# A change to a kernel

A Trainium2 kernel in raw Bass. Each change is traced through the code before it is run; then its result is given, and at the end why.

## The inputs

From the reference program:

~~~python
kernel_name = 'mk_seq_postln_d2_jaxref_r8_7d7fcf'
~~~

The reference program's inputs, by name, type and shape:

~~~text
L0_attn_x: float32 [8, 256, 128]
L0_attn_Wq: float32 [128, 128]
L0_attn_bq: float32 [128]
L0_attn_Wk: float32 [128, 128]
L0_attn_bk: float32 [128]
L0_attn_Wv: float32 [128, 128]
L0_attn_bv: float32 [128]
L0_attn_Wo: float32 [128, 128]
L0_attn_bo: float32 [128]
L0_ffn_Ws: float32 [128, 8]
L0_ffn_bs: float32 [8]
L0_ffn_W1: float32 [8, 128, 512]
L0_ffn_b1: float32 [8, 512]
L0_ffn_W2: float32 [8, 512, 128]
L0_ffn_b2: float32 [8, 128]
L1_attn_Wq: float32 [128, 128]
L1_attn_bq: float32 [128]
L1_attn_Wl: float32 [128, 32]
L1_attn_bl: float32 [32]
L1_attn_Wk: float32 [32, 128]
L1_attn_bk: float32 [128]
L1_attn_Wv: float32 [32, 128]
L1_attn_bv: float32 [128]
L1_attn_Wo: float32 [128, 128]
L1_attn_bo: float32 [128]
L1_ffn_keys: float32 [16, 128]
L1_ffn_w1: float32 [16, 512, 128]
L1_ffn_b1: float32 [16, 512]
L1_ffn_w2: float32 [16, 128, 512]
L1_ffn_b2: float32 [16, 128]
L1_ffn_rw: float32 [16, 128]
L1_ffn_rb: float32 [16]
~~~

## The kernel

This version passes the check below. Parts that the changes do not touch are left out, as marked.

~~~python
from contextlib import ExitStack
import numpy as np
import concourse.bass as bass
from concourse import mybir
F32 = mybir.dt.float32
F16 = mybir.dt.float16
BF16 = mybir.dt.bfloat16
I32 = mybir.dt.int32
ALU = mybir.AluOpType
ACT = mybir.ActivationFunctionType
AX = mybir.AxisListType
P = 128
TOK = 2048
NT = TOK // P
L = 256
NB = TOK // L
# ... lines 17 to 22 left out
SCALE = float(np.float32(1.0) / np.sqrt(np.float32(HD)))
EPS = 1e-5
E0, E1 = 8, 16
F = 512
NF = F // P
CAP = TOK // E0
TOPK = 4
LAT = 32
CH = 512
NROWS = [E0 * NT, E1 * NT]
KT = [n // P for n in NROWS]
NJT = [E0 * CAP // P, TOK * TOPK // P + E1]
DUMMY = TOK
ROWS = TOK
XW = [P + E0 + 1, P + 2 * E1]
EARLY = 12
TURN = [(0, 4), (4, 8), (8, 12), (12, 14), (14, 16)]
WB, W2AT = F, F + NF
WROW = W2AT + F
FIRST, LAST = -6, 4
PADT = 4
NBITS = 30
def soft_units(u):
    return {2: [0], 3: [1], 4: [2], 5: [3], 6: [4], 7: [5, 6], 8: [7], 9: [8], 10: [9], 11: [10, 11],
            12: [12], 13: [13], 14: [14], 15: [15]}.get(u, [])
def soft_units_alone(u):
    return soft_units(2) + soft_units(3) if u == 1 else soft_units(u + 2) if u > 1 else []
def program(nc, d):
    ctx = ExitStack()
    with ctx:
        def sb(name, shape, dt=F32):
            return ctx.enter_context(nc.sbuf_tensor(name, shape, dt))
        def sem(name):
            return ctx.enter_context(nc.semaphore(name))
        ident = sb("ident", [P, P])
        ident_h = sb("ident_h", [P, P], F16)
        tri = sb("tri", [P, P], BF16)
        ones_b = sb("ones_b", [P, P], BF16)
        ones = sb("ones", [P, P])
        bits = sb("bits", [P, NBITS // 2 * 4], I32)
        ropec = sb("ropec", [P, 2, HD])
# ... lines 64 to 79 stand in the diff
        rwT = sb("rwT", [P, E1])
        rb = sb("rb", [P, E1])
# ... lines 82 to 88 stand in the diff
        stats = sb("stats", [P, NT, 6])
        mv = sb("mv", [P, NT, 2])
        rstd = sb("rstd", [P, NT])
# ... lines 92 to 98 stand in the diff
        rt2 = sb("rt2", [P, 2, 2 * P])
        aug = [sb(f"aug{i}", [P, 2, 2 * H, HP], F16) for i in range(2)]
        vaug = [sb(f"vaug{i}", [P, 2, H, HP]) for i in range(2)]
        QT = [sb(f"QT{i}", [P, NJ, L], F16) for i in range(2)]
        KB = [sb(f"KB{i}", [P, NJ, 4, L], F16) for i in range(2)]
        QT2 = sb("QT2", [P, NJ, L], F16)
        mx = sb("mx", [P, 2, H])
        mneg = sb("mneg", [P, 2, H])
        prob = sb("prob", [P, 8, 2, L])
        OT = sb("OT", [P, 2, 2, L])
        rden = sb("rden", [P, 2, 16])
        on = sb("on", [P, 2, H, HD])
        oxT = sb("oxT", [P, L])
        lg = sb("lg", [P, NT, E1])
        pr = sb("pr", [P, NT, E1])
        pr0 = pr[:, :, :].rearrange("p t e -> p (t e)")[:, 0:P]
        prob_of = [pr0.rearrange("p (t e) -> p t e", e=E0), pr[:, :, :]]
        gate = sb("gate", [P, NT, 2 * E1])
        dest = gate[:, :, E1:2 * E1]
        row_base = sb("row_base", [P, NT])
        gtm = sb("gtm", [P, NT, E1])
        eqm = sb("eqm", [P, NT, E1])
        eqb = sb("eqb", [P, NT, E0], BF16)
        cum = [sb(f"cum{i}", [P, NT, E1 // 2 + E1]) for i in range(2)]
        cmp_ = sb("cmp", [P, NT, E1])
        score = cmp_[:, :, 0:E1]
        cnt = sb("cnt", [P, E0], BF16)
        prT = sb("prT", [P, P])
        passed = [sb(f"passed{c}", [P, P], BF16) for c in range(3)]
        same_col = sb("same_col", [P, P], BF16)
        col = sb("col", [P, NT])
        col2 = sb("col2", [P, NT])
        xsq = XB[:, :, :]
        xn2 = sb("xn2", [P, NT])
        top8 = sb("top8", [P, NT, 8])
        thr = sb("thr", [P, 1])
        warm = sb("warm", [P, 1])
        eps = sb("eps", [P, 1])
        thr_wide = sb("thr_wide", [P, P])
        cand = sb("cand", [P, 4])
        need = sb("need", [P, E0])
# ... lines 140 to 142 left out
        cuts = np.cumsum([0, 4 * W2AT, 4 * (P + 2 * E1)])
# ... lines 144 to 151 left out
        own_sum = Wflat[:, E0 * WROW:E0 * WROW + TOK].rearrange("p (t c) -> p t c", c=P)
# ... lines 153 to 162 left out
        before = sb("before", [P, P], BF16)
# ... lines 164 to 173 left out
        selz = sb("selz", [P, 1 + E1 * NT], BF16)
        nrow = sb("nrow", [P, 2], BF16)
        padi = sb("padi", [P, 2], I32)
        padb = sb("padb", [P, 2], BF16)
        lo = sb("lo", [P, 2])
        padp = sb("padp", [P, 2])
        lom = sb("lom", [P, 2, NJT[1]])
        RH = sb("RH", [P, 2, P + 1], F16)
        indj = sb("indj", [P, 2, NJT[1]], F16)
        ej_tab = sb("ej_tab", [P, NJT[1] + 2 * PADT], I32)
        gcol = sb("gcol", [P, 8])
        ind = sb("ind", [P, 2, 2, P], F16)
        hit = sb("hit", [P, 2, P])
        tok = sb("tok", [P, 2, 1])
        tpad = sb("tpad", [P, 2, 1])
        idx_g = sb("idx_g", [P, 4], I32)
        idx_s = sb("idx_s", [P, 8], I32)
        bank = [ctx.enter_context(nc.psum_tensor(f"bank{i}", [P, 512], F32)) for i in range(8)]
        half = [b[:, :].bitcast(F16) for b in bank]
        S1B, STB, OTB, M5, M6, M7 = (0, 1), (2, 3), 4, 5, 6, 7
        consts_in = sem("consts_in")
        weights_in = sem("weights_in")
        stream_in = sem("stream_in")
        bias_in = sem("bias_in")
        first_in = sem("first_in")
        x_in = sem("x_in")
        zeroed = sem("zeroed")
        xr_ready = [sem("xr_ready0"), sem("xr_ready1")]
        lat_done = sem("lat_done")
        lat_ready = sem("lat_ready")
        proj_done = sem("proj_done")
        qkv_ready = sem("qkv_ready")
        rope_step = sem("rope_step")
        split_step = sem("split_step")
        aug_ready = sem("aug_ready")
        vaug_ready = sem("vaug_ready")
        tq_done = sem("tq_done")
        tq_ready = sem("tq_ready")
        tk_done = sem("tk_done")
# ... lines 213 to 218 stand in the diff
        m_step = sem("m_step")
        m_ready = sem("m_ready")
        tq2_done = sem("tq2_done")
        tq2_ready = sem("tq2_ready")
        st_done = sem("st_done")
        exp_done = sem("exp_done")
        av_done = sem("av_done")
        ot_ready = sem("ot_ready")
        bt_done = sem("bt_done")
        rden_ready = sem("rden_ready")
        on_ready = sem("on_ready")
        ox_done = sem("ox_done")
        ox_ready = sem("ox_ready")
        pj_done = sem("pj_done")
        y_ready = sem("y_ready")
        batch_stats = sem("batch_stats")
        var_ready = sem("var_ready")
        rstd_ready = sem("rstd_ready")
        scale_ready = sem("scale_ready")
        neg_ready = sem("neg_ready")
        tail_dve = sem("tail_dve")
        tail_pool = sem("tail_pool")
        turned = sem("turned")
        xt_ready = sem("xt_ready")
        br_ready = sem("br_ready")
        root_ready = sem("root_ready")
        shift_ready = sem("shift_ready")
        join_dve = sem("join_dve")
        join_act = sem("join_act")
        join_turned = sem("join_turned")
        join_xt = sem("join_xt")
        count_ready = sem("count_ready")
        wr_ready = sem("wr_ready")
        ksq_done = sem("ksq_done")
        lg_done = sem("lg_done")
        rstep = sem("rstep")
        lsh_ready = sem("lsh_ready")
        lexp_ready = sem("lexp_ready")
        xsq_ready = sem("xsq_ready")
# ... lines 258 to 311 left out
        def proj_bank(b, t):
            return bank[2 * b + t if isinstance(b, int) and b < 2 else M5]
        def latent_bank(b):
            return bank[OTB if isinstance(b, int) and b == 1 else M5]
# ... lines 316 to 354 left out
        def sum_buffer(j):
            e = j // (CAP // P)
            return 2 if e == E0 - 1 else e % 2
# ... lines 358 to 361 left out
        def rope(engine, lay, b, par):
# ... lines 363 to 367 left out
            cos = ropec[:, :, :].unsqueeze(2).to_broadcast([P, 2, n, HD])
            sin = ropes[:, :, :].unsqueeze(2).to_broadcast([P, 2, n, HD])
# ... lines 370 to 382 left out
        def build_aug(engine, lay, b, par):
# ... lines 384 to 392 left out
            one = ones[:, 0:HD].unsqueeze(1).unsqueeze(1).to_broadcast([P, H, 2, HD])
            for t in range(2):
# ... lines 395 to 398 left out
                qin = s4[:, t, 0:H, :].unsqueeze(2).to_broadcast([P, H, 2, HD])
                kin = s4[:, t, H:2 * H, :].unsqueeze(2).to_broadcast([P, H, 2, HD])
# ... lines 401 to 416 left out
        def _(sp):
            sp.dma_start(XT[:, 0:2 * L], d["xT"][:, 0:2 * L]).then_inc(stream_in, 16)
            sp.dma_start(wqkv0[:, :], d["wqkv0"]).then_inc(stream_in, 16)
            sp.dma_start(braw[:, :], d["braw"]).then_inc(bias_in, 16)
            sp.dma_start(ident[:, :], d["c_ident"]).then_inc(bias_in, 16)
# ... lines 422 to 424 left out
            sp.dma_start(XT[:, 2 * L:TOK], d["xT"][:, 2 * L:TOK]).then_inc(x_in, 16)
            for lay in range(2):
                sp.dma_start(bo[lay][:, :], d[f"bo{lay}"].to_broadcast([P, P])).then_inc(weights_in, 16)
                sp.dma_start(wo[lay][:, :], d[f"wo{lay}"]).then_inc(weights_in, 16)
            for dst, src in ((wq1, "wq1"), (wl1, "wl1"), (bl1, "bl1"), (wkv1, "wkv1"), (ws0, "ws0"),
                             (keysT, "keysT"), (rwT, "rwT"), (b2[0], "b2_0"), (b2[1], "b2_1")):
                sp.dma_start(dst[:], d[src]).then_inc(weights_in, 16)
            sp.dma_start(bs0[:, :], d["bs0"].to_broadcast([P, E0])).then_inc(weights_in, 16)
            sp.dma_start(rb[:, :], d["rb"].to_broadcast([P, E1])).then_inc(weights_in, 16)
# ... lines 434 to 446 left out
            def batch_in(lay, b, slot):
# ... lines 448 to 450 left out
                sp.dma_start(xr[:, slot, :], XT[:, bass.ds(b * L, L)]).then_inc(xr_ready[slot], 16)
            def batches_in(lay):
                n = (E0, E1)[lay] // (NB // 2)
# ... lines 454 to 474 left out
            def tokens_out(lay):
                E = (E0 + 1, 2 * E1)[lay]
# ... lines 477 to 514 left out
            def weights_ahead():
                sp.wait_ge(ej_ready, 2)
                sp.wait_ge(w_in, 48 * (E0 + E1))
# ... lines 518 to 526 left out
            sp.wait_ge(zeroed, 2)
            sp.dma_start(xs[1][TOK:TOK + 4 * P, :], d["c_blank"]).then_inc(scratch_in, 16)
            for n in range(3):
                sp.dma_start(runs(sums_d[n]), zero[:, 0:P].unsqueeze(1).to_broadcast([P, NT, P])).then_inc(scratch_in, 16)
# ... lines 531 to 544 left out
        def _(pool):
            nc.gpsimd.memset(ones[:, :], 1.0)
            nc.gpsimd.memset(zero[:, :], 0.0)
            nc.gpsimd.memset(ones_b[:, :], 1.0)
# ... lines 549 to 556 left out
            last.then_inc(zeroed, 1)
            pool.wait_ge(zeroed, 2)
            def build_vaug(lay, b, par):
# ... lines 560 to 565 left out
                one = ones[:, 0:HD].unsqueeze(1).unsqueeze(1).to_broadcast([P, 2, H, HD])
                nc.gpsimd.tensor_tensor(vaug[par][:, :, :, 0:HD], v, one, ALU.mult).then_inc(vaug_ready, 1)
            def stream_and_bias(lay):
                nc.gpsimd.tensor_tensor(XB[:, :, :], X[:, :, :], bo[lay][:, :].unsqueeze(1).to_broadcast([P, NT, P]),
# ... lines 570 to 629 left out
            def place_of_each_choice(n):
# ... lines 631 to 642 left out
                nc.gpsimd.tensor_tensor(dest[:, at, :], cum[0][:, at, Z:Z + E1],
                                        row_base[:, at].unsqueeze(2).to_broadcast([P, m, E1]),
# ... lines 645 to 680 left out
        def _(pe):
# ... lines 682 to 693 left out
            def st(lay, b, par, v):
# ... lines 695 to 704 left out
                for kt in range(2):
                    last = nc.tensor.matmul(st_bank(b, v)[:, L * kt:L * kt + L],
# ... lines 707 to 709 left out
            def av(lay, b, par, j, kt):
# ... lines 711 to 719 left out
                for q in range(4):
                    last = nc.tensor.matmul(bank[OTB][HP * q:HP * q + HP, L * (j % 2):L * (j % 2) + L],
# ... lines 722 to 725 left out
            def bt(lay, b, pair):
                g = b + NB * lay
                pe.wait_ge(ot_ready, 2 * g + pair + 1)
                for t in range(2):
                    for jj in range(2):
                        at = P * (2 * t + jj)
                        last = nc.tensor.transpose(bank[M7][:, at:at + P], OT[:, pair, jj, P * t:P * t + P], ident[:, :])
                last.then_inc(bt_done, 1)
            def pe_iteration(lay, i, par, mx_on, soft_on, front_on, tail_on):
                g = i + NB * lay
                nxt = 1 - par
                for u in range(16):
# ... lines 738 to 741 left out
                    if u == 1 and soft_on:
                        pe.wait_ge(m_ready, g)
                        for j in range(NJ):
                            for t in range(2):
                                last = nc.tensor.transpose(half[M5][:, L * j + P * t:L * j + P * t + P],
# ... lines 747 to 768 left out
                    if u == 6 and tail_on:
                        pe.wait_ge(on_ready, 2 * (g - 2) + 2)
                        for t in range(2):
                            last = nc.tensor.transpose(bank[M7][:, P * t:P * t + P], on[:, t, :, :], ident[:, :])
                        last.then_inc(ox_done, 1)
                    if u == 9 and tail_on:
                        pe.wait_ge(ox_ready, g - 1)
                        for t in range(2):
                            last = nc.tensor.matmul(bank[M7][:, P * t:P * t + P], oxT[:, P * t:P * t + P], wo[lay][:, :],
                                                    start=True, stop=True)
                        last.then_inc(pj_done, 1)
                    if isinstance(i, int) and i >= NB:
                        tail_turns(lay, i, u)
                    if u in (7, 8) and soft_on:
                        av(lay, i - 1, nxt, 0, u - 7)
                    if u in (10, 11) and soft_on:
                        av(lay, i - 1, nxt, 1, u - 10)
                    if u == 12 and front_on:
                        query_transposes(lay, i + 1, nxt)
                    if u == 13 and front_on:
                        key_transposes(lay, i + 1, nxt)
                    if u == 14 and soft_on:
                        if tail_on:
                            pe.wait_ge(y_ready, g - 1)
                        bt(lay, i - 1, 0)
                    if u in (14, 15) and soft_on:
                        av(lay, i - 1, nxt, 2, u - 14)
            def stream(b, par, at, n):
                if isinstance(b, int) and b < 2:
                    return XT[:, b * L + at:b * L + at + n]
                return xr[:, par, at:at + n]
            def xr_wait(lay, b, par):
                if not (isinstance(b, int) and b < 2):
                    pe.wait_ge(xr_ready[par], 8 * (b - par) + 8 * (NB - 2) * lay)
            def m5_read(b, g):
                if not (isinstance(b, int) and b < 2):
                    pe.wait_ge(tq_ready, g - 1)
                    if not (isinstance(b, int) and b <= 2):
                        pe.wait_ge(tq2_ready, 2 * (g - 2))
            def front_latent(lay, b, par):
# ... lines 809 to 815 stand in the diff
                if lay == 1:
                    if t == 0:
                        pe.wait_ge(lat_ready, b + 1)
                    if t == 1 and not (isinstance(b, int) and b < 2):
                        pe.wait_ge(qkv_ready, 2 * g + 1)
                    front_query(b, par, t)
                    front_latent_product(b, t)
                    return
                if t == 0:
                    xr_wait(lay, b, par)
                    m5_read(b, g)
                if t == 1 and not (isinstance(b, int) and b < 2):
# ... lines 828 to 839 stand in the diff
            def query_transposes(lay, b, par):
                g = b + NB * lay
                pe.wait_ge(aug_ready, g + 1)
                if not (isinstance(b, int) and b in (0, NB - 1)):
                    pe.wait_ge(qkv_ready, 2 * g + 4)
                for j in range(NJ):
                    for t in range(2):
                        last = nc.tensor.transpose(half[M5][:, L * j + P * t:L * j + P * t + P],
                                                   aug[par][:, t, 4 * j:4 * j + 4, :], ident_h[:, :])
                last.then_inc(tq_done, 1)
            def key_transposes(lay, b, par):
                g = b + NB * lay
                if not (isinstance(b, int) and b == 0):
                    pe.wait_ge(kb_act, 2 * g)
                    pe.wait_ge(kb_dve, 2 * g)
                for j in range(NJ):
                    for t in range(2):
                        last = nc.tensor.transpose(half[M6][:, L * j + P * t:L * j + P * t + P],
                                                   aug[par][:, t, H + 4 * j:H + 4 * j + 4, :], ident_h[:, :])
                last.then_inc(tk_done, 1)
            def tail_turn(lay, n):
                t0, t1 = TURN[n]
                if n == 0:
                    pe.wait_ge(tail_dve, 3 * lay + 1)
                    if lay == 1:
                        pe.wait_ge(br_ready, 1)
                elif n < 3:
                    pe.wait_ge(tail_pool, 2 * lay + n)
                else:
                    pe.wait_ge(tail_dve, 3 * lay + n - 1)
                wait_for(pe, xt_ready, 5 * lay + n)
                for t in range(t0, t1):
                    at = P * (t - t0)
                    last = nc.tensor.transpose(bank[M6][:, at:at + P], X[:, t, :], ident[:, :])
                last.then_inc(turned, 1)
            def tail_logits(lay, n):
                t0, t1 = TURN[n]
                w, E = (ws0, wr1)[lay], (E0, E1)[lay]
                pe.wait_ge(xt_ready, 5 * lay + n + 1)
# ... lines 879 to 904 left out
            def join_turn(c):
# ... lines 906 to 908 left out
                for t in range(4):
                    if t == join_by_vector(c):
                        pe.wait_ge(join_act, c + 1)
                    last = nc.tensor.transpose(bank[M7][:, P * t:P * t + P], X[:, 4 * c + t, :], ident[:, :])
                last.then_inc(join_turned, 1)
            def gate_bias(lay, E):
                pe.wait_ge(gate_ready, 2)
                for c in range(4):
                    for t in range(4):
                        last = nc.tensor.transpose(bank[c][0:E, P * t:P * t + P], gate[:, 4 * c + t, 0:E], ident[:, :])
                    last.then_inc(gt_done, 1)
                for c in range(4):
                    pe.wait_ge(gt_ready, c + 1)
                    for t in range(4):
                        last = nc.tensor.matmul(bank[c][:, P * t:P * t + P], gateT[0:E, P * (4 * c + t):P * (4 * c + t + 1)],
                                                b2[lay][:, :], start=True, stop=True)
                    last.then_inc(gb_done, 1)
            def slot_table(lay):
# ... lines 927 to 942 left out
                for k in range(K):
# ... lines 944 to 946 left out
                    if k == 1:
                        nc.tensor.matmul(bank[6][:, at], ones_b[:, :], nrow[:, 0:1], start=False, stop=False)
# ... lines 949 to 953 left out
                last.then_inc(lo_done, 1)
                pe.wait_ge(indj_ready, 1)
                for k in range(K):
                    last = nc.tensor.matmul(bank[6][:, P:P + NJT[lay]], dexp[:, k, :], indj[:, k, 0:NJT[lay]],
                                            start=(k == 0), stop=(k == K - 1))
                last.then_inc(ej_done, 1)
                pe.wait_ge(ej_ready, 2)
            pe_experts = [pe.alloc_register(f"pe_expert{i}") for i in range(4)]
            def slot_bank(base, q):
                return bank[base + q % 2][:, 0:P]
            def pe_slots(lay, j, s):
                k = j + NJT[0] * lay
                if is_tile(lay, j + 2):
                    q = (s + 2) % 4
                    pe.wait_ge(gathered[q], 4 * (k + 2 - q) + 16)
                    wait_for(pe, xsT_ready, k + 1)
                    nc.tensor.transpose(slot_bank(0, q), xg[:, q, 0:P], ident[:, :]).then_inc(tp_done, 1)
                if is_tile(lay, j):
                    pe.wait_ge(xsT_ready, k + 1)
                    if lay == 1:
                        pe.wait_ge(wc_in[s % 4], 4 * (j - s % 4) + 16)
                    wait_for(pe, gelu_done, k - 1)
                    for f in range(NF):
                        w1 = wc[:, s % 4, P * f:P * f + P] if lay else W[:, j // (CAP // P), P * f:P * f + P]
                        last = nc.tensor.matmul(bank[2 + s % 2][:, P * f:P * f + P], w1, xsT[:, s % 4, :],
                                                start=True, stop=True)
                    last.then_inc(h_done, 1)
                if is_tile(lay, j + 5):
                    q = (s + 5) % 2
                    pe.wait_ge(ind_ready, k + 6)
                    wait_for(pe, idx_ready, k + 4)
                    for c in range(KT[lay]):
                        last = nc.tensor.matmul(bank[4 + q][:, 0:P + 1], ind[:, q, c, :], RH[:, c, :], start=(c == 0),
                                                stop=(c == KT[lay] - 1))
                    last.then_inc(list_done, 1)
                if is_tile(lay, j - 2):
                    q = (s - 2) % 4
                    e = tile_expert(pe, lay, j, -2, s, pe_experts)
# ... lines 992 to 998 stand in the diff
                        w2 = W[:, bass.ds(e, 1), at] if lay else W[:, e, at]
                        last = nc.tensor.matmul(slot_bank(6, q), hid[:, q, f, :], w2, start=(lay == 1 and f == 0),
                                                stop=(f == NF - 1))
                    last.then_inc(eo_done, 1)
# ... lines 1003 to 1009 stand in the diff
                if lay == 0:
                    first_product(0, 0)
                    first_product(0, 1)
                    pe.wait_ge(zeroed, 2)
                    pe.wait_ge(bias_step, 7)
                    first_bias(0, 0)
                    first_bias(0, 1)
                    first_product(1, 0)
                    first_bias(1, 0)
                    first_product(1, 1)
                    first_bias(1, 1)
                    pe.wait_ge(first_in, 16 * N_FIRST)
                    query_transposes(lay, 0, 0)
                    key_transposes(lay, 0, 0)
                else:
                    join_turn(0)
                    pe.wait_ge(join_xt, 1)
                    front_latent(lay, 0, 0)
                    pe.wait_ge(bias_step, 14)
                    for t in range(2):
                        front_query(0, 0, t)
                    pe.wait_ge(lat_ready, 1)
                    for t in range(2):
                        front_latent_product(0, t)
                    front_latent(lay, 1, 1)
                    query_transposes(lay, 0, 0)
                    key_transposes(lay, 0, 0)
                    front_proj(lay, 1, 1, 0)
                pe_iteration(lay, 0, 0, True, False, True, False)
                pe_iteration(lay, 1, 1, True, True, True, False)
                if lay == 0:
                    pe.wait_ge(weights_in, 16 * N_WEIGHT)
                    pe.wait_ge(consts_in, 16 * N_CONST)
                with pe.Fori(1, NB // 2 - 1) as ih:
                    i = 2 * ih
                    pe_iteration(lay, i, 0, True, True, True, True)
                    pe_iteration(lay, i + 1, 1, True, True, True, True)
                pe_iteration(lay, NB - 2, 0, True, True, True, True)
# ... lines 1048 to 1052 left out
                if lay == 0:
                    pe.wait_ge(prob_ready, 2)
                    nc.tensor.transpose(bank[4][:, 0:P], pr0, ident[:, :]).then_inc(prob_turned, 1)
# ... lines 1056 to 1060 left out
                    nc.tensor.transpose(bank[4][:, 0:P], thr_wide[:, :], ident[:, :]).then_inc(thr_turned, 1)
                    pe.wait_ge(cnt_ready, NBITS // 2 + 1)
                    nc.tensor.matmul(bank[6][:, 0:E0], ones_b[:, :], cnt[:, 0:E0], start=True,
                                     stop=True).then_inc(count_done, 1)
                    pe.wait_ge(tie_ready, 1)
                    nc.tensor.matmul(bank[7][:, 0:NT * E0], tri[:, :], eqb[:, :, :], start=True, stop=False)
                    for before_by in range(1, NT):
                        last = nc.tensor.matmul(bank[7][:, E0 * before_by:NT * E0], ones_b[:, :],
# ... lines 1069 to 1071 left out
                pe.wait_ge(w_in, 48 * (E0 + E1 * lay))
# ... lines 1073 to 1076 left out
        def _(act):
            def act_iteration(lay, i, par, mx_on, soft_on, front_on, tail_on):
                g = i + NB * lay
                nxt = 1 - par
                for u in range(16):
                    if u == 1 and soft_on:
                        for part in range(2):
# ... lines 1084 to 1087 left out
                            nc.scalar.copy(QT2[:, at, :], half[M5][:, 2 * L * part:2 * L * part + 2 * L])\
# ... lines 1089 to 1117 left out
                    if u == 7 and tail_on:
                        act.wait_ge(ox_done, g - 1)
                        nc.scalar.copy(oxT[:, :], bank[M7][:, 0:L]).then_inc(ox_ready, 1)
# ... lines 1121 to 1132 left out
            def lat_evac(b):
# ... lines 1134 to 1136 left out
                nc.scalar.activation(latT[0:LAT, :], latent_bank(b)[0:LAT, 0:L], ACT.Identity,
                                     bias=bl1[:, 0:1]).then_inc(lat_ready, 1)
            def keys_evac(lay, b, par, pair):
# ... lines 1140 to 1143 left out
                for q in range(2):
                    rows, js = slice(HP * q, HP * q + HP), slice(2 * pair, 2 * pair + 2)
                    last = nc.scalar.copy(KB[par][rows, js, q, :],
                                          half[M6][rows, 2 * L * pair:2 * L * pair + 2 * L].rearrange(
                                              "p (j k) -> p j k", j=2))
                last.then_inc(kb_act, 1)
            def front_evac(lay, b, par, t):
# ... lines 1151 to 1158 left out
                nc.scalar.copy(qk_of(lay, par)[:, t, :], proj_bank(b, t)[:, 0:2 * P])
                nc.scalar.copy(vraw[par][:, t, :], proj_bank(b, t)[:, 2 * P:3 * P]).then_inc(qkv_ready, 1)
# ... lines 1161 to 1206 left out
            act.wait_ge(zeroed, 2)
            table_for(ACT.Exp)
            for lay in range(2):
# ... lines 1210 to 1240 left out
                E = (E0, E1)[lay]
# ... lines 1242 to 1244 left out
                if lay == 0:
                    act.wait_ge(prob_ready, 2)
                    nc.scalar.copy(gate[:, :, 0:E0], prob_of[0]).then_inc(gate_ready, 1)
                table_for((ACT.Gelu_apprx_tanh, ACT.Gelu)[lay])
                act.wait_ge(w_in, 48 * (E0 + E1 * lay))
# ... lines 1250 to 1260 left out
        def _(dve):
# ... lines 1262 to 1308 left out
            def keys_evac(lay, b, par, pair):
# ... lines 1310 to 1313 left out
                for q in range(2, 4):
                    rows, js = slice(HP * q, HP * q + HP), slice(2 * pair, 2 * pair + 2)
                    last = nc.vector.tensor_copy(KB[par][rows, js, q, :],
                                                 half[M6][rows, 2 * L * pair:2 * L * pair + 2 * L].rearrange(
# ... lines 1318 to 1325 left out
            def norm(lay, b, pair):
# ... lines 1327 to 1333 left out
                for t in range(2):
                    last = nc.vector.tensor_tensor(on[:, t, 8 * pair:8 * pair + 8, :], o[:, 8 * t:8 * t + 8, 0:HD],
                                                   rden[:, pair, 8 * t:8 * t + 8].unsqueeze(2).to_broadcast([P, 8, HD]),
# ... lines 1337 to 1407 left out
            def bc(ap, m, E):
                return ap.unsqueeze(2).to_broadcast([P, m, E])
            def soft_logits(n):
                at, m = (slice(0, EARLY), slice(EARLY, NT))[n], (EARLY, NT - EARLY)[n]
                lgv = lg[:, at, 0:E0]
                dve.wait_ge(lg_done, n + 1)
                raw = (bank[M5], bank[2])[n][:, 0:m * E0].rearrange("p (t e) -> p t e", e=E0)
                step(nc.vector.tensor_tensor(lgv, raw, bs0[:, :].unsqueeze(1).to_broadcast([P, m, E0]), ALU.add))
                step(nc.vector.tensor_reduce(col[:, at], lgv, AX.X, ALU.max))
                nc.vector.tensor_tensor(lgv, lgv, bc(col[:, at], m, E0), ALU.subtract).then_inc(lsh_ready, 1)
            def soft_scaled(n):
# ... lines 1419 to 1423 left out
                nc.vector.tensor_tensor(prv, prv, bc(col2[:, at], m, E0), ALU.mult).then_inc(prob_ready, 1)
            def select_first_layer():
                E = E0
# ... lines 1427 to 1434 left out
                for n in range(NBITS // 2):
                    step(nc.vector.tensor_tensor(cand[:, :].bitcast(I32), thr[:, 0:1].bitcast(I32).to_broadcast([P, 4]),
# ... lines 1437 to 1446 left out
                nc.vector.tensor_copy(thr_wide[:, :], thr[:, 0:1].to_broadcast([P, P])).then_inc(thr_ready, 1)
                dve.wait_ge(thr_turned, 1)
                tb = bank[4][:, 0:E].unsqueeze(1).to_broadcast([P, NT, E])
# ... lines 1450 to 1458 left out
                step(nc.vector.tensor_tensor(cmp_[:, :, 0:E], rank, need[:, :].unsqueeze(1).to_broadcast([P, NT, E]),
# ... lines 1460 to 1466 left out
            def choice_scores(n):
# ... lines 1468 to 1471 left out
                step(nc.vector.tensor_tensor(sc, raw, br1[:, :].unsqueeze(1).to_broadcast([P, m, E1]), ALU.add))
# ... lines 1473 to 1585 left out
            def slot_table(lay):
# ... lines 1587 to 1591 left out
                if lay == 0:
# ... lines 1593 to 1596 left out
                    nc.vector.tensor_tensor(lom[:, 0, 0:J], lo[:, 0:1].to_broadcast([P, J]), tile_at[:, 0:J],
# ... lines 1598 to 1607 left out
                step(nc.vector.tensor_tensor(lom[:, 0:K, 0:J], lo[:, 0:K].unsqueeze(2).to_broadcast([P, K, J]),
                                             tile_at[:, 0:J].unsqueeze(1).to_broadcast([P, K, J]), ALU.subtract))
# ... lines 1610 to 1617 left out
            def dve_slots(lay, j, s):
                k = j + NJT[0] * lay
                if is_tile(lay, j + 4):
                    q, at = s % 2, bass.ds(j + 4, 1)
                    dve.wait_ge(list_done, k + 5)
                    nc.vector.tensor_scalar(hit[:, q, :], bank[4 + q][:, 0:P], slot_at[:, at], bank[4 + q][:, P:P + 1],
                                            ALU.is_le, ALU.add, accum_out=tok[:, q, :]).then_inc(lstep, 1)
                    if lay == 0:
                        dve.wait_ge(lstep, k + 5)
                        nc.vector.tensor_copy(idx_g[:, s % 4:s % 4 + 1], tok[:, q, :]).then_inc(idx_ready, 1)
                    else:
                        done = NJT[0] + 2 * (j + 4)
                        dve.wait_ge(lstep, done + 1)
                        nc.vector.scalar_tensor_tensor(out=tpad[:, q, :], in0=tok[:, q, :], scalar=float(DUMMY),
                                                       in1=pcol[:, s % 4:s % 4 + 1], op0=ALU.is_ge,
                                                       op1=ALU.mult).then_inc(lstep, 1)
                        dve.wait_ge(lstep, done + 2)
                        nc.vector.tensor_tensor(idx_g[:, s % 4:s % 4 + 1], tok[:, q, :], tpad[:, q, :],
                                                ALU.add).then_inc(idx_ready, 1)
                if is_tile(lay, j + 6):
                    q = s % 2
                    wait_for(dve, list_done, k + 5)
                    for c in range(KT[lay]):
                        last = nc.vector.tensor_scalar(ind[:, q, c, :], slot_in[:, :],
                                                       lom[:, c, bass.ds(j + 6, 1)], None, ALU.is_ge)
                    last.then_inc(ind_ready, 1)
                if is_tile(lay, j + 2):
                    q, q8 = (s + 2) % 4, (s + 2) % 8
                    e = tile_expert(dve, lay, j, 2, s, dve_experts)
                    dve.wait_ge(gathered[q], 4 * (k + 2 - q) + 16)
                    landed(dve, k - 6, q)
                    to = bass.ds(e + P + E1, 1) if lay else slice(P + E0, P + E0 + 1)
                    nc.vector.tensor_copy(idx_s[:, q8:q8 + 1], xg[:, q, to])
                    wait_for(dve, yo_ready, k - 5)
                    nc.vector.tensor_copy(gcol[:, q8:q8 + 1], xg[:, q, bass.ds(e + P, 1)]).then_inc(gcol_ready, 1)
                if lay == 1 and isinstance(j, int) and j == 3:
                    count_tiles()
            nc.vector.memset(selz[:, 0:1], 0.0)
# ... lines 1656 to 1662 stand in the diff
            def bias_split(at, done):
                bias_next(nc.vector.tensor_copy(bpart[0][:, at], braw[:, at]), done + 1)
                bias_next(nc.vector.tensor_tensor(brest[:, at], braw[:, at], bpart[0][:, at], ALU.subtract), done + 2)
                bias_next(nc.vector.tensor_copy(bpart[1][:, at], brest[:, at]), done + 3)
# ... lines 1667 to 1675 stand in the diff
            dve.wait_ge(zeroed, 2)
            for lay in range(2):
                if lay == 0:
                    rope(dve, lay, 0, 0)
                    build_aug(dve, lay, 0, 0)
                q_evac(lay, 0, 0)
                keys_evac(lay, 0, 0, 0)
                keys_evac(lay, 0, 0, 1)
                dve_iteration(lay, 0, 0, True, False, True, False)
                dve_iteration(lay, 1, 1, True, True, True, False)
                dve.wait_ge(xb_ready, lay + 1)
                with dve.Fori(1, NB // 2 - 1) as ih:
                    i = 2 * ih
                    dve_iteration(lay, i, 0, True, True, True, True)
                    dve_iteration(lay, i + 1, 1, True, True, True, True)
                dve_iteration(lay, NB - 2, 0, True, True, True, True)
                dve_iteration(lay, NB - 1, 1, True, True, False, True)
                if lay == 0:
                    dve.wait_ge(weights_in, 16 * N_WEIGHT)
                    dve.wait_ge(consts_in, 16 * N_CONST)
                    nc.vector.tensor_tensor(ksq[:, :], keysT[:, :], keysT[:, :], ALU.mult).then_inc(wr_ready, 1)
                    nc.vector.scalar_tensor_tensor(out=wr1[:, :], in0=keysT[:, :], scalar=2.0, in1=rwT[:, :],
                                                   op0=ALU.mult, op1=ALU.add).then_inc(wr_ready, 1)
                dve_iteration(lay, NB, 0, False, True, False, True)
                dve_iteration(lay, NB + 1, 1, False, False, False, True)
                if lay == 0:
                    select_first_layer()
                else:
                    select_second_layer()
                slot_table(lay)
                slot_steps(lay, dve, lambda j, s: dve_slots(lay, j, s))
                if lay == 0:
                    layers_joined()
                else:
                    choices_summed()
def shape_constants():
    inv = (np.float32(1.0) / np.float32(10000.0) ** (np.arange(0, HD, 2, dtype=np.float32) / np.float32(HD))).astype(np.float32)
    ang = np.arange(L, dtype=np.float32)[:, None] * inv[None, :]
    cos, sin = np.cos(ang).astype(np.float32), np.sin(ang).astype(np.float32)
    lay = lambda a: np.ascontiguousarray(a.reshape(2, P, HD).transpose(1, 0, 2))
    low = 1 << np.arange(NBITS - 2, -1, -2)
    bit = np.stack([low, 2 * low, 3 * low, 0 * low], 1).reshape(-1).astype(np.int32)
    wide = lambda v: np.tile(v.astype(np.float32)[None, :], (P, 1))
    rows = np.arange(E1 * NT)
    first = (rows % NT == 0) & (rows > 0)
    return {
        "c_ident": np.eye(P, dtype=np.float32),
        "c_ident_h": np.eye(P, dtype=np.float16),
        "c_slot_in": wide(np.arange(P)).astype(np.float16),
        "c_tile_at": wide(P * np.arange(NJT[1])),
        "c_slot_at": wide(P * np.arange(NJT[1])) + np.arange(P, dtype=np.float32)[:, None],
        "c_row_base": (NT * np.arange(P)[:, None] + np.arange(NT)[None, :] - TOK).astype(np.float32),
        "c_blank": np.concatenate([np.zeros((4 * P, P + E1)), np.tile(TOPK * TOK + np.arange(4 * P)[:, None], (1, E1))],
                                  1).astype(np.float32),
        "c_pcol": (np.arange(P)[:, None] + P * np.arange(4)[None, :]).astype(np.float32),
        "c_dtok": np.ascontiguousarray(np.where(first, -P * (NT - 1), np.where(rows > 0, P, 0)).astype(np.float32).reshape(2, P).T),
        "c_dexp": np.ascontiguousarray(np.repeat(first.astype(np.float16).reshape(2, P).T[:, :, None], P, axis=2)),
        "c_bits": np.tile(bit[None, :], (P, 1)),
        "c_ropec": lay(np.concatenate([cos, cos], 1)),
        "c_ropes": lay(np.concatenate([-sin, sin], 1)),
    }
def kernel(**inputs):
    import ml_dtypes
    import concourse.bacc as _bacc
    from concourse.bass_utils import run_bass_kernel_spmd as _run
    a = {k: np.asarray(v) for k, v in inputs.items()}
    x = a["L0_attn_x"].reshape(TOK, P)
    row = lambda v: v.reshape(1, -1)
    arrays = {
        "x": x, "xT": x.T,
        "wqkv0": np.concatenate([a["L0_attn_Wq"].T, a["L0_attn_Wk"].T, a["L0_attn_Wv"].T], 1),
        "braw": np.repeat(row(np.concatenate([a["L0_attn_bq"], a["L0_attn_bk"], a["L0_attn_bv"], a["L1_attn_bq"]])),
                          3, axis=0),
# ... lines 1749 to 1764 stand in the diff
    k, r = np.arange(P)[:, None], np.arange(P)[None, :]
    zero, one = np.zeros((P, 1)), np.ones((P, 1))
    flags = {
        "tri": k <= r, "triX": np.concatenate([k <= r, one], 1), "triC": np.concatenate([k > r, zero], 1),
        "same_e": k // NT == r // NT, "same_col": k % E0 == r % E0, "before": k < r, "pad_before": (k % NT == 0) & (k // NT < r // NT),
        "first_row": (k % NT == 0) & (r >= 0), "shift": (k == r - 1) & (r % NT == 0), "cross": (k == P - 1) & (r == 0),
    }
    for name, v in flags.items():
        consts["c_" + name] = v.astype(ml_dtypes.bfloat16)
    arrays.update(consts)
    nc = _bacc.Bacc("TRN2", target_bir_lowering=False, num_devices=1)
    d = {}
    for name, v in arrays.items():
        d[name] = nc.dram_tensor("in_" + name, v.shape, mybir.dt.from_np(v.dtype), kind="ExternalInput").ap()
    d["xs0"] = nc.dram_tensor("xs0", (ROWS, XW[0]), F32, kind="Internal").ap()
    d["xs1"] = nc.dram_tensor("xs1", (TOK + 4 * P, XW[1]), F32, kind="Internal").ap()
    for par in range(3):
        d[f"sum0{par}"] = nc.dram_tensor(f"sum0{par}", (ROWS, P), F32, kind="Internal").ap()
    d["parts"] = nc.dram_tensor("parts", (TOPK * TOK + 4 * P, P), F32, kind="Internal").ap()
    d["out"] = nc.dram_tensor("out", (TOK, P), F32, kind="ExternalOutput").ap()
    program(nc, d)
    r = _run(nc, [{"in_" + k: v for k, v in arrays.items()}], core_ids=[0])
    return np.asarray(r.results[0]["out"]).reshape(NB, L, P)
~~~

## The check

Each version is built for the chip and then run in the instruction-level simulator with its race detector on. The run must end, and the outputs must be finite and agree with the reference within bounds. A version can fail by a data race, a semaphore race, a deadlock, NaN or inf, wrong values, a read of memory that it has not written, or a refusal by the build. The simulator fills memory that was never written with NaN and refuses most reads of bytes that still belong to an earlier tile.

## Change 1, to the kernel above

~~~diff
--- before.py
+++ after.py
@@ -64,16 +64,16 @@
         ropes = sb("ropes", [P, 2, HD])
         wqkv0 = sb("wqkv0", [P, 3 * P])
         braw = sb("braw", [3, 4 * P])
-        bsplit = sb("bsplit", [3, 4 * P], BF16)
+        bsplit = sb("bsplit", [P, 4 * P], BF16)
         bpart = [sb(f"bpart{i}", [3, 4 * P], BF16) for i in range(3)]
         brest = sb("brest", [3, 4 * P])
         wo = [sb("wo0", [P, P]), sb("wo1", [P, P])]
         bo = [sb("bo0", [P, P]), sb("bo1", [P, P])]
         XB = sb("XB", [P, NT, P])
         wq1 = sb("wq1", [P, P])
-        wl1 = sb("wl1", [P, LAT])
+        wl1 = sb("wl1", [P, P])
         bl1 = sb("bl1", [LAT, 1])
-        wkv1 = sb("wkv1", [LAT + 1, 2 * P])
+        wkv1 = sb("wkv1", [P, 2 * P])
         ws0 = sb("ws0", [P, E0])
         bs0 = sb("bs0", [P, E0])
         keysT = sb("keysT", [P, E1])
@@ -82,7 +82,7 @@
         wr1 = sb("wr1", [P, E1])
         ksq = sb("ksq", [P, E1])
         br1 = sb("br1", [P, E1])
-        b2 = [sb("b2_0", [E0, P]), sb("b2_1", [E1, P])]
+        b2 = [sb("b2_0", [P, P]), sb("b2_1", [E1, P])]
         X = sb("X", [P, NT, P])
         XT = sb("XT", [P, TOK])
         Y = sb("Y", [P, NT, P])
@@ -92,7 +92,7 @@
         nmr = sb("nmr", [P, NT])
         mhalf = sb("mhalf", [P, NT])
         xr = sb("xr", [P, 2, L])
-        latT = sb("latT", [LAT + 1, L])
+        latT = sb("latT", [P, L])
         qk = sb("qk", [P, 2, 2 * P])
         vraw = [sb(f"vraw{i}", [P, 2, P]) for i in range(2)]
         rt1 = sb("rt1", [P, 2, 2 * P])
@@ -213,6 +213,7 @@
         kb_act = sem("kb_act")
         kb_dve = sem("kb_dve")
         bias_step = sem("bias_step")
+        rows_ready = sem("rows_ready")
         xb_ready = sem("xb_ready")
         s1_done = sem("s1_done")
         s1_used = sem("s1_used")
@@ -809,7 +810,7 @@
                 g = b + NB * lay
                 xr_wait(lay, b, par)
                 m5_read(b, g)
-                nc.tensor.matmul(latent_bank(b)[0:LAT, 0:L], wl1[:, :], stream(b, par, 0, L), start=True,
+                nc.tensor.matmul(latent_bank(b)[:, 0:L], wl1[:, :], stream(b, par, 0, L), start=True,
                                  stop=True).then_inc(lat_done, 1)
             def front_proj(lay, b, par, t):
                 g = b + NB * lay
@@ -828,12 +829,12 @@
                     pe.wait_ge(qkv_ready, 2 * g + 1)
                 out = proj_bank(b, t)
                 nc.tensor.matmul(out[:, 0:3 * P], stream(b, par, P * t, P), wqkv0[:, :], start=True, stop=False)
-                nc.tensor.matmul(out[:, 0:3 * P], ones_b[0:3, :], bsplit[:, 0:3 * P], start=False,
+                nc.tensor.matmul(out[:, 0:3 * P], ones_b[:, :], bsplit[:, 0:3 * P], start=False,
                                  stop=True).then_inc(proj_done, 1)
             def front_query(b, par, t):
                 out = proj_bank(b, t)
                 nc.tensor.matmul(out[:, 0:P], stream(b, par, P * t, P), wq1[:, :], start=True, stop=False)
-                nc.tensor.matmul(out[:, 0:P], ones_b[0:3, :], bsplit[:, 3 * P:4 * P], start=False, stop=True)
+                nc.tensor.matmul(out[:, 0:P], ones_b[:, :], bsplit[:, 3 * P:4 * P], start=False, stop=True)
             def front_latent_product(b, t):
                 nc.tensor.matmul(proj_bank(b, t)[:, P:3 * P], latT[:, P * t:P * t + P], wkv1[:, :], start=True,
                                  stop=True).then_inc(proj_done, 1)
@@ -992,7 +993,7 @@
                     pe.wait_ge(gelu_done, k - 1)
                     wait_for(pe, yo_ready, k - 3)
                     if lay == 0:
-                        nc.tensor.matmul(slot_bank(6, q), ident[0:E0, e:e + 1].to_broadcast([E0, P]), b2[0][:, :],
+                        nc.tensor.matmul(slot_bank(6, q), ident[:, e:e + 1].to_broadcast([P, P]), b2[0][:, :],
                                          start=True, stop=False)
                     for f in range(NF):
                         at = slice(W2AT + P * f, W2AT + P * f + P)
@@ -1003,7 +1004,7 @@
             def first_product(b, t):
                 nc.tensor.matmul(proj_bank(b, t)[:, 0:3 * P], stream(b, b, P * t, P), wqkv0[:, :], start=True, stop=False)
             def first_bias(b, t):
-                nc.tensor.matmul(proj_bank(b, t)[:, 0:3 * P], ones_b[0:3, :], bsplit[:, 0:3 * P], start=False,
+                nc.tensor.matmul(proj_bank(b, t)[:, 0:3 * P], ones_b[:, :], bsplit[:, 0:3 * P], start=False,
                                  stop=True).then_inc(proj_done, 1)
             pe.wait_ge(stream_in, 32)
             for lay in range(2):
@@ -1656,7 +1657,8 @@
             nc.vector.memset(eps[:, :], EPS)
             for i in range(2):
                 nc.vector.memset(cum[i][:, :, 0:E1 // 2], 0.0)
-            nc.vector.memset(latT[LAT:LAT + 1, :], 1.0).then_inc(zeroed, 1)
+            nc.vector.memset(bsplit[:, :], 0.0).then_inc(rows_ready, 1)
+            nc.vector.memset(latT[:, :], 1.0).then_inc(zeroed, 1)
             def bias_next(ins, n):
                 ins.then_inc(bias_step, 1)
                 dve.wait_ge(bias_step, n)
@@ -1667,9 +1669,10 @@
                 bias_next(nc.vector.tensor_tensor(bpart[2][:, at], brest[:, at], bpart[1][:, at], ALU.subtract), done + 4)
                 bias_next(nc.vector.tensor_scalar(brest[:, at], bpart[0][:, at], ident[0:3, 0:1], None, ALU.mult), done + 5)
                 for r in range(1, 3):
-                    out = bsplit if r == 2 else brest
+                    out = bsplit[0:3, :] if r == 2 else brest
                     bias_next(nc.vector.scalar_tensor_tensor(out=out[:, at], in0=bpart[r][:, at], scalar=ident[0:3, r:r + 1],
                                                              in1=brest[:, at], op0=ALU.mult, op1=ALU.add), done + 5 + r)
+            dve.wait_ge(rows_ready, 1)
             dve.wait_ge(bias_in, 32)
             bias_split(slice(0, 3 * P), 0)
             dve.wait_ge(first_in, 16 * N_FIRST)
@@ -1749,16 +1752,17 @@
         "wo0": a["L0_attn_Wo"].T, "bo0": row(a["L0_attn_bo"]),
         "wo1": a["L1_attn_Wo"], "bo1": row(a["L1_attn_bo"]),
         "wq1": a["L1_attn_Wq"],
-        "wl1": a["L1_attn_Wl"], "bl1": a["L1_attn_bl"].reshape(LAT, 1),
+        "wl1": np.concatenate([a["L1_attn_Wl"], np.zeros((P, P - LAT), np.float32)], 1), "bl1": a["L1_attn_bl"].reshape(LAT, 1),
         "wkv1": np.concatenate([np.concatenate([a["L1_attn_Wk"], a["L1_attn_Wv"]], 1),
-                                row(np.concatenate([a["L1_attn_bk"], a["L1_attn_bv"]]))], 0),
+                                row(np.concatenate([a["L1_attn_bk"], a["L1_attn_bv"]])),
+                                np.zeros((P - LAT - 1, 2 * P), np.float32)], 0),
         "ws0": a["L0_ffn_Ws"], "bs0": row(a["L0_ffn_bs"]),
         "keysT": a["L1_ffn_keys"].T, "rwT": a["L1_ffn_rw"].T, "rb": row(a["L1_ffn_rb"]),
         "w1_0": a["L0_ffn_W1"], "w2_0": a["L0_ffn_W2"],
         "w1_1": a["L1_ffn_w1"].transpose(0, 2, 1), "w2_1": a["L1_ffn_w2"].transpose(0, 2, 1),
         "b1_0": a["L0_ffn_b1"].reshape(E0, NF, P).transpose(0, 2, 1),
         "b1_1": a["L1_ffn_b1"].reshape(E1, NF, P).transpose(0, 2, 1),
-        "b2_0": a["L0_ffn_b2"], "b2_1": a["L1_ffn_b2"],
+        "b2_0": np.concatenate([a["L0_ffn_b2"], np.zeros((P - E0, P), np.float32)], 0), "b2_1": a["L1_ffn_b2"],
     }
     arrays = {k: np.ascontiguousarray(v) for k, v in arrays.items()}
     consts = shape_constants()
~~~

### Trace

1. The hunks, in order:
   - Buffers: `bsplit` goes from 3 to 128 partitions. `wl1` goes from 32 to 128 columns. `wkv1`, `b2[0]` and `latT` go from 33, 8 and 33 partitions to 128.
   - One semaphore is added, `rows_ready`.
   - The latent matmul writes `latent_bank(b)[:, 0:L]` instead of partitions 0 to 31 (bank 4 or 5).
   - The bias matmuls (`front_proj`, `front_query`, `first_bias`) contract over 128 rows of `ones_b` and `bsplit`.
   - The layer 0 slot bias contracts over 128 rows of `ident` and `b2[0]`.
   - DVE zeroes `bsplit`, fills all of `latT` with 1.0, and waits on `rows_ready` before `bias_split`. The last bias write goes to `bsplit[0:3, :]`.
   - The host pads `wl1`, `wkv1` and `b2_0` with zeros.

2. Shapes. `wl1` is 128 x (32 + 96), matching `[P, P]`. `wkv1` is 32 + 1 + 95 = 128 rows of 256. `b2_0` is 8 + 120 = 128 rows of 128. The loads use `dst[:]` from `d[src]`, so both sides agree. The number of loads, and with it `16 * N_WEIGHT`, is unchanged.

3. Space. A tensor with few partitions already reserves its bytes on all 128, so adding partitions costs nothing per partition. Only `wl1` grows, from 128 to 512 bytes, which is +384. The total cannot be formed, since allocation lines are left out. One more semaphore joins the list.

4. `bsplit`: who writes rows 3 to 127 before PE reads them? `nc.vector.memset(bsplit[:, :], 0.0).then_inc(rows_ready, 1)` writes all 512 columns. Does the later write to rows 0 to 2 race with it on the same engine? The Trainium skill's VectorE page warns that the drain between instructions does not make a same-engine read-after-write safe. Here `dve.wait_ge(rows_ready, 1)` stands before `bias_split`, and `rows_ready` has one increment and one wait. The memset has therefore completed before any step of the split.

5. The split, run by hand with done = 0. Increments 1 to 5 make the parts and the first product in `brest`. r = 1 writes `brest` (step 6), and r = 2 writes `bsplit[0:3, :][:, 0:384]` (step 7). Each is followed by its own wait. `bpart`, `brest` and `ident[0:3, r:r + 1]` still have 3 partitions, as does the sliced output. Slicing a slice is a form already used (`dest[:, at, :]`).

6. PE's read. It waits `zeroed` 2, then `bias_step` 7, then runs `first_bias(0, 0)`. DVE reaches step 7 only after the `rows_ready` wait, so PE is ordered after the memset as well as after the split. In layer 1 the wait is `bias_step` 14, and columns 384 to 511 of rows 3 to 127 come from the same memset. The call of the second split is left out; the count of 14 is what two splits give.

7. Bias value. `ones_b` is set over 128 x 128 by Pool, and PE waits `zeroed` 2. The sum over k is three parts plus 125 products 1 x 0, so the bias is unchanged. Both operands are bf16 with 128 partitions starting at 0. The preceding product wrote the same bank and columns with `start=True` over all quadrants, so the bias still adds.

8. `latT`. The memset now also covers rows 0 to 31, which ACT fills in `lat_evac`. Could the memset land after ACT's write? It increments `zeroed`, and ACT starts with `act.wait_ge(zeroed, 2)`. The printed increments are one from Pool and one from DVE, so 2 needs both. PE also passed `pe.wait_ge(zeroed, 2)`. Rows 33 to 127 stay 1.0 and meet zero rows of `wkv1`; row 32 still carries the key and value bias. The result is finite and the same.

9. The latent matmul. Stationary `wl1` is 128 x 128 and moving is 128 x 256 fp32; the output is 1 KiB per partition, within one bank. Partitions 32 to 127 receive zeros. Who else holds those partitions?
   - Batch 0 of layer 1 uses bank 5, and batch 1 uses bank 4 (`OTB`). Bank 4 or 5 held the layer 0 slot lists, read by `hit` from `bank[4 + q][:, 0:P]`. Those single instructions cover partitions 0 to 31 and the same columns as the former latent write, so the order that protected quadrant 0 protects the rest.
   - From batch 2 on, M5 is shared with the query transposes and the projections. `m5_read` waits `tq_ready` g - 1 and, from batch 3, `tq2_ready` 2(g - 2). The visible QT2 copy reads `half[M5]` without a partition slice, so its completion frees every quadrant. The body of `q_evac` is left out.

10. Accumulation bits. The Trainium skill's PSUM page says a starting matmul clears bits for the bank in each quadrant it writes, so three more quadrants are now cleared. Is a group open in M5 then? `front_query` issues its start and bias adjacently on PE, and `front_latent_product` is a complete one-matmul group. None is interrupted by a latent matmul. The following overwrite of M5 by `front_query` at t = 0 waits `lat_ready` b + 1, so ACT has read the latent first.

11. Layer 0 slot bias. `ident[:, e:e + 1].to_broadcast([P, P])` is one-hot at partition e for every output row, so it selects row e of `b2[0]`, with e below 8. Rows 8 to 127 are loaded zeros. `ident` is complete by `bias_in`. PE's `weights_in` wait precedes the expert phase.

12. Does another user of `b2[0]` now mismatch? `gate_bias` multiplies `gateT[0:E]` by `b2[lay][:, :]`; with lay 0 it would be 8 against 128 rows. Its call is left out, but it waits `gate_ready` 2, while the layer 0 path shows a single increment. Layer 0 already adds its bias in the slots (`start=(lay == 1 and f == 0)`). It therefore belongs to layer 1, where `b2[1]` is unchanged.

13. Weighing. The riskiest new access is the latent write to quadrants 1 to 3 of banks 4 and 5. `m5_read` and the whole-partition readers close it as far as printed. The fresh bytes of `bsplit` are closed by `dve.wait_ge(rows_ready, 1)` followed by `bias_step`. What remains open is 384 bytes of SBUF and the unprinted readers. The forecast is that the version will pass.

Verdict before the run: it passes the check (chance of passing: 88 in 100).

### Result

The version passed the check. It also gave the right result on a Trainium2 chip.

## Why change 1 passed

A near version failed with a data race:

~~~text
RaceCondition: Single-core race (core 0)
WRITE(latT) without proper synchronization with prior op WRITE(latT) which is DVE instruction #6, but this WRITE is only synchronized with DVE instructions through #0.
Prior Instruction I-7661 : DVE Memset out=[dt.float32@latT_set:[[256, 128], [1, 256]]] mode=Const constant=0 
Current Instruction I-7662 : DVE Memset out=[dt.float32@latT_set+8192:[[256, 1], [1, 256]]] mode=Const constant=1065353216  update:S[zeroed]++1
~~~

From that version to this one:

~~~diff
--- before.py
+++ after.py
@@ -214,4 +214,5 @@
         kb_dve = sem("kb_dve")
         bias_step = sem("bias_step")
+        rows_ready = sem("rows_ready")
         xb_ready = sem("xb_ready")
         s1_done = sem("s1_done")
@@ -1657,7 +1658,6 @@
             for i in range(2):
                 nc.vector.memset(cum[i][:, :, 0:E1 // 2], 0.0)
-            nc.vector.memset(bsplit[:, :], 0.0)
-            nc.vector.memset(latT[:, :], 0.0)
-            nc.vector.memset(latT[LAT:LAT + 1, :], 1.0).then_inc(zeroed, 1)
+            nc.vector.memset(bsplit[:, :], 0.0).then_inc(rows_ready, 1)
+            nc.vector.memset(latT[:, :], 1.0).then_inc(zeroed, 1)
             def bias_next(ins, n):
                 ins.then_inc(bias_step, 1)
@@ -1673,4 +1673,5 @@
                     bias_next(nc.vector.scalar_tensor_tensor(out=out[:, at], in0=bpart[r][:, at], scalar=ident[0:3, r:r + 1],
                                                              in1=brest[:, at], op0=ALU.mult, op1=ALU.add), done + 5 + r)
+            dve.wait_ge(rows_ready, 1)
             dve.wait_ge(bias_in, 32)
             bias_split(slice(0, 3 * P), 0)
~~~

The place where the near version broke was the fill of `latT`. Row 32 must hold 1.0 to carry the key and value bias, and rows 33 to 127, newly contracted, must hold something finite. The near version wrote zeros over all of `latT`, then 1.0 over row 32, as adjacent DVE memsets with nothing between them. Its message names exactly this pair: the second write starts at `latT_set+8192`, which is 32 rows of 256, inside the first write's 128 rows.

Here one `nc.vector.memset(latT[:, :], 1.0)` replaces both, so no second DVE fill exists to order. Its 1.0 in rows 33 to 127 is harmless because `wkv1` is padded there with `np.zeros((P - LAT - 1, 2 * P), np.float32)`. ACT overwrites rows 0 to 31 only after `act.wait_ge(zeroed, 2)`.

The deciding rule comes from the message: overlapping writes by two DVE instructions need synchronization. The VectorE page points the same way, though its measurements are of read-after-write, not of two writes.

`bsplit` also has two overlapping DVE writes: a memset, then the split's write to rows 0 to 2. `rows_ready` and `dve.wait_ge(rows_ready, 1)` order them. The message does not name `bsplit`, and whether dropping that wait alone would be refused is not run.

The trace in hindsight. The trace's reasons hold: step 4 closed the `bsplit` pair by `dve.wait_ge(rows_ready, 1)`, and step 8 closed `latT` through `zeroed` and the zero rows of `wkv1`. No step's conclusion is found false, but step 9 says "the same columns" too loosely: the printed `hit` instruction reads columns 0 to 128 of the bank, while the latent write covers columns 0 to 255. Steps 6, 9 and 12 lean in part on lines left out: the second split's call, the body of `q_evac` and the call of `gate_bias`. The pass settles for the check the doubts left in step 13, the extra 384 bytes and the unprinted readers of banks 4 and 5; the correct chip run shows the right result there too. Step 13 ranked the PSUM quadrants as riskiest, while the near version broke at the `latT` fill.

To carry over. When a buffer is widened and filled by memset, check that no second write to any part of it follows on the same engine without a wait. If one fill value serves all rows, check that the other operand's padding cancels it.
